# A change to a kernel

A Trainium2 kernel in raw Bass for eight cores. Each change is traced through the code before it is run; then its result is given, and at the end why.

## The inputs

From the reference program:

~~~python
kernel_name = 'mk_sandwich_d1_jaxref_1024_f8de48'
def setup_inputs(seed: int = 0):
    np.random.seed(seed)
    _w = jnp.asarray
    def _L0_attn_setup():
        import math
        import jax, jax.numpy as jnp
        import numpy as np
        NUM_HEAD = 16
        BLOCK_SIZE = 2048
        def get_slopes(n):
            def pow2(n):
                start = 2 ** (-2 ** (-(math.log2(n) - 3)))
                return [start * start ** i for i in range(n)]
            if math.log2(n).is_integer():
                return pow2(n)
            c = 2 ** math.floor(math.log2(n))
            return pow2(c) + get_slopes(2 * c)[0::2][:n - c]
        key = jax.random.key(seed)
        ks = jax.random.split(key, 5)
        B, T, C = (4, 2048, 1024)
        x = jax.random.normal(ks[0], (B, T, C), dtype=jnp.float32)
        Wq = 0.02 * jax.random.normal(ks[1], (C, C), dtype=jnp.float32)
        Wk = 0.02 * jax.random.normal(ks[2], (C, C), dtype=jnp.float32)
        Wv = 0.02 * jax.random.normal(ks[3], (C, C), dtype=jnp.float32)
        Wo = 0.02 * jax.random.normal(ks[4], (C, C), dtype=jnp.float32)
        return {'x': x, 'Wq': Wq, 'Wk': Wk, 'Wv': Wv, 'Wo': Wo}
    _L0_attn_in = _L0_attn_setup()
    def _L0_ffn_setup():
        import jax, jax.numpy as jnp
        import numpy as np
        E = 8
        TOP_K = 2
        LN_EPS = 1e-05
        def _layernorm(x, g, b):
            mu = jnp.mean(x, axis=-1, keepdims=True)
            var = jnp.var(x, axis=-1, keepdims=True)
            return (x - mu) * jax.lax.rsqrt(var + LN_EPS) * g + b
        key = jax.random.key(seed)
        ks = jax.random.split(key, 4)
        B, T, H, HF = (4, 2048, 1024, 2048)
        s_in = 1.0 / np.sqrt(H)
        s_hid = 1.0 / np.sqrt(HF)
        return {'x': jax.random.normal(ks[0], (B, T, H), dtype=jnp.float32), 'ln_g': jnp.ones((H,), dtype=jnp.float32), 'ln_b': jnp.zeros((H,), dtype=jnp.float32), 'rW': jax.random.normal(ks[1], (H, E), dtype=jnp.float32) * s_in, 'rb': jnp.zeros((E,), dtype=jnp.float32), 'W1': jax.random.normal(ks[2], (E, H, HF), dtype=jnp.float32) * s_in, 'b1': jnp.zeros((E, HF), dtype=jnp.float32), 'W2': jax.random.normal(ks[3], (E, HF, H), dtype=jnp.float32) * s_hid, 'b2': jnp.zeros((E, H), dtype=jnp.float32)}
    _L0_ffn_in = _L0_ffn_setup()
    _d = {
        "L0_attn_x": _L0_attn_in["x"],
        "L0_attn_Wq": _L0_attn_in["Wq"],
        "L0_attn_Wk": _L0_attn_in["Wk"],
        "L0_attn_Wv": _L0_attn_in["Wv"],
        "L0_attn_Wo": _L0_attn_in["Wo"],
        "L0_ffn_ln_g": _L0_ffn_in["ln_g"],
        "L0_ffn_ln_b": _L0_ffn_in["ln_b"],
        "L0_ffn_rW": _L0_ffn_in["rW"],
        "L0_ffn_rb": _L0_ffn_in["rb"],
        "L0_ffn_W1": _L0_ffn_in["W1"],
        "L0_ffn_b1": _L0_ffn_in["b1"],
        "L0_ffn_W2": _L0_ffn_in["W2"],
        "L0_ffn_b2": _L0_ffn_in["b2"],
    }
    _x0 = _d["L0_attn_x"]
    _d["L0_attn_x"] = jax.random.normal(jax.random.fold_in(jax.random.key(seed), 1), (8, 2048, 1024), dtype=_x0.dtype)
    del _x0
    return _d
~~~

## The kernel

This version passes the check below. Parts that the changes do not touch are left out, as marked.

~~~python
import math
import contextlib
import numpy as np
import concourse.bass as bass
import concourse.mybir as mybir
from concourse.bass_utils import run_bass_kernel_spmd
F32 = mybir.dt.float32
BF16 = mybir.dt.bfloat16
U8 = mybir.dt.uint8
I32 = mybir.dt.int32
U32 = mybir.dt.uint32
AF = mybir.ActivationFunctionType
# ... lines 13 to 15 left out
NH = 16
HD = 64
E = 8
HF = 2048
EPS = 1e-5
# ... lines 21 to 27 stand in the diff
    m = {}
    col = 0
    for h in range(NH):
        qw = QW[h]
        for qb in range(T // qw):
            qe = qb * qw + qw - 1
            for kb in range(qe // 128 + 1):
                m[(h, qb, kb)] = col
                col += 1
# ... lines 37 to 58 stand in the diff
AR_OB = 155648
# ... lines 60 to 66 stand in the diff
        return [start * start ** i for i in range(m)]
    if math.log2(n).is_integer():
# ... lines 69 to 71 left out
def build_core_program(T=2048):
    assert T == BLK
    TC = T // 128
    QC = T // 512
    NB = 23
    NCH = 4
    NTAB = E * NCH * 128
    FAR = 1 << 20
    ZROW = 520
    SLOTS = E * BLK
# ... lines 82 to 85 left out
    Wv = nc.dram_tensor("Wv", [C, C], F32, kind="ExternalInput").ap()
    Wo = nc.dram_tensor("Wo", [C, C], F32, kind="ExternalInput").ap()
    W1 = nc.dram_tensor("W1", [E, C, HF], F32, kind="ExternalInput").ap()
    W2 = nc.dram_tensor("W2", [E, HF, C], F32, kind="ExternalInput").ap()
    b2v = nc.dram_tensor("b2", [E, C], F32, kind="ExternalInput").ap()
    rWv = nc.dram_tensor("rW", [C, E], F32, kind="ExternalInput").ap()
    lgb = nc.dram_tensor("lgb", [128, 2 * CCH], F32, kind="ExternalInput").ap()
    b1r = nc.dram_tensor("b1r", [128, FCH * E], F32, kind="ExternalInput").ap()
    rbc = nc.dram_tensor("rbc", [128, E], F32, kind="ExternalInput").ap()
    amap, acols = _acol_map(T)
    alibi_in = nc.dram_tensor("alibi", [128, acols], F32, kind="ExternalInput").ap()
    nmask_in = nc.dram_tensor("nmask", [128, 128], BF16, kind="ExternalInput").ap()
    ident_in = nc.dram_tensor("ident", [128, 128], BF16, kind="ExternalInput").ap()
    tri_in = nc.dram_tensor("tri", [128, 256], BF16, kind="ExternalInput").ap()
    rtab_in = nc.dram_tensor("rtab", [128, RT_COLS], F32, kind="ExternalInput").ap()
# ... lines 101 to 107 stand in the diff
    w1rows = W1.rearrange("e c f -> (e c) f")
    w2d = nc.dram_tensor("w2d", [NTAB, 4096], BF16, kind="Internal").ap()
    steps = [(c, pi, kb) for c in range(QC) for pi in range(NH // 2) for kb in range(4 * c + 4)]
    S = len(steps)
    pair_end = {}
    for i, (c, pi, kb) in enumerate(steps):
        if kb == 4 * c + 3:
            pair_end[i] = c * 8 + pi
    NPAIR = QC * 8
    T_HID = 12
# ... lines 118 to 125 stand in the diff
        if n < 72:
            return (n - 40) // 8 % 3, 2, n % 8
        return (n - 72) // 8, 3, n % 8
    def half_slot(k):
        if k < 40:
            return k
        if k < 48:
# ... lines 133 to 141 stand in the diff
            n_kv += 1
            ev_no.append(n_kv)
    es = contextlib.ExitStack()
    with es:
        arena = es.enter_context(nc.sbuf_tensor("arena", [128, AR_TOTAL], U8))
        ar_base = nc.lookup_mloc(arena).addr
        def vt(name, shape, dtype, byte_off):
            return nc.alloc_sbuf_tensor_at(name, shape, dtype, offset=ar_base + byte_off)
        qT = [vt("qT%d" % i, [128, CCH * 512], BF16, AR_Q + i * 8192) for i in range(2)]
        kv_off = [AR_KV, AR_KV + KV_STEP, AR_KV + 2 * KV_STEP, AR_WP]
        kT = [vt("kT%d" % i, [128, CCH * 512], BF16, kv_off[i]) for i in range(QC)]
        vg = [vt("vg%d" % i, [128, 32 * RW], BF16, kv_off[i] + 8192) for i in range(QC)]
        lbr_s = vt("lbr_s", [128, CCH * 128], F32, kv_off[2])
        wp = [vt("wp%d" % i, [128, 4096], BF16, AR_WP + i * 8192) for i in range(6)]
        zTc = [vt("zTc%d" % i, [128, CCH * 512], BF16, off)
               for i, off in enumerate((AR_AT, AR_AT + 8192, AR_H, AR_X1))]
        xpp = vt("xpp", [128, 4096], F32, AR_XPP)
        z1pp = vt("z1pp", [128, 3072], BF16, AR_Z1)
# ... lines 160 to 167 stand in the diff
        zTl = vt("zTl", [128, 4 * C], BF16, AR_ZTL)
        zrow = vt("zrow", [128, 2 * ZROW], I32, AR_ZROW)
        zrowl = vt("zrowl", [128, 4 * ZROW], I32, AR_ZRL)
        hid = [vt("hid%d" % i, [128, FCH * 256], BF16, AR_HID + i * 8192) for i in range(2)]
        zT = [vt("zT%d" % i, [128, CCH * 256], BF16, AR_ZT + i * 4096) for i in range(2)]
        ob = [vt("ob%d" % i, [128, C], F32, AR_OB + i * 4096) for i in range(2)]
        zg = [vt("zg%d" % i, [128, 2 * ZROW], I32, AR_ZG + i * 8 * ZROW) for i in range(2)]
        tb = vt("tb", [128, 1024], F32, AR_TB)
        stF = vt("stF", [128, TC * 24], F32, AR_STF)
        ring = [vt("ring%d" % i, [128, 4096], BF16, AR_RING + i * 8192) for i in range(16)]
        accT = [vt("accT%d" % i, [128, 4 * C], F32, AR_RING + i * 16384) for i in range(4)]
        x1T = [vt("x1T%d" % i, [128, 4 * C], F32, AR_RING + 65536 + i * 16384) for i in range(4)]
        lgb_s = es.enter_context(nc.sbuf_tensor("lgb_s", [128, 2 * CCH], F32))
        rbc_s = es.enter_context(nc.sbuf_tensor("rbc_s", [128, E], F32))
        ident_s = es.enter_context(nc.sbuf_tensor("ident_s", [128, 128], BF16))
        tri_s = es.enter_context(nc.sbuf_tensor("tri_s", [128, 256], BF16))
        rtab_s = es.enter_context(nc.sbuf_tensor("rtab_s", [128, RT_COLS], F32))
        idtab_s = es.enter_context(nc.sbuf_tensor("idtab_s", [128, 17], I32))
        rW_s = es.enter_context(nc.sbuf_tensor("rW_s", [128, CCH * E], F32))
        rWg_s = es.enter_context(nc.sbuf_tensor("rWg_s", [128, CCH * E], BF16))
        b2_s = es.enter_context(nc.sbuf_tensor("b2_s", [8, C], BF16))
# ... lines 189 to 196 stand in the diff
        b1g = [es.enter_context(nc.sbuf_tensor("b1g%d" % i, [128, FCH], F32)) for i in range(2)]
        stP = es.enter_context(nc.sbuf_tensor("stP", [128, 128], F32))
        st3 = es.enter_context(nc.sbuf_tensor("st3", [128, TC * 40], F32))
        lgS = es.enter_context(nc.sbuf_tensor("lgS", [128, 4 * 64], F32))
        mskS = es.enter_context(nc.sbuf_tensor("mskS", [128, TC * 16], BF16))
        macS = es.enter_context(nc.sbuf_tensor("macS", [128, (TC + 1) * 8], BF16))
        slotF = es.enter_context(nc.sbuf_tensor("slotF", [128, TC * 2], F32))
        slotI = es.enter_context(nc.sbuf_tensor("slotI", [128, TC * 2], I32))
        ebS = es.enter_context(nc.sbuf_tensor("ebS", [128, NB], F32))
        zidx = es.enter_context(nc.sbuf_tensor("zidx", [128, 2 * NB], I32))
        widx1 = es.enter_context(nc.sbuf_tensor("widx1", [128, CCH * NB], I32))
        widx = es.enter_context(nc.sbuf_tensor("widx", [128, NCH * NB], I32))
        tokI = es.enter_context(nc.sbuf_tensor("tokI", [128, 2 * NB], I32))
        wv = es.enter_context(nc.sbuf_tensor("wv", [128, 4 * NB], F32))
        wsum = es.enter_context(nc.sbuf_tensor("wsum", [128, 2 * NB], F32))
        epsv = es.enter_context(nc.sbuf_tensor("epsv", [128, 1], F32))
        ps = es.enter_context(nc.psum_tensor("ps", [128, 8 * 512], F32))
        PB = [ps[:, i * 512:(i + 1) * 512] for i in range(8)]
        PBT = [ps[:, i * 512:(i + 1) * 512].bitcast(BF16) for i in range(8)]
# ... lines 216 to 222 stand in the diff
        s_z3out, s_z3in = sem("s_z3_store"), sem("s_z3_load")
        s_x1st = [sem("s_x1_store0"), sem("s_x1_store1")]
        s_accst = [sem("s_acc_store0"), sem("s_acc_store1")]
        s_pc = [sem("s_precast%d" % i) for i in range(4)]
        s_zi, s_zs = sem("s_zero_rows"), [sem("s_zscatter%d" % i) for i in range(6)]
        s_zg = [sem("s_zg0"), sem("s_zg1")]
        s_b1 = sem("s_b1_of_block")
        s_first = [sem("s_first%d" % i) for i in range(8)]
        s_ring = [sem("s_ring%d" % i) for i in range(16)]
        s_sca = [sem("s_scatter0"), sem("s_scatter1")]
        s_accl = [sem("s_acc_load%d" % i) for i in range(8)]
        s_x1l = [sem("s_x1_load%d" % i) for i in range(4)]
        s_y = sem("s_y_store")
        s_init, s_st0, s_rs0, s_z0 = sem("s_init"), sem("s_st0"), sem("s_rs0"), sem("s_z0")
# ... lines 237 to 245 stand in the diff
        s_mask, s_wd, s_rank, s_slot = sem("s_mask8"), sem("s_wdense"), sem("s_rank"), sem("s_slot")
        s_wT, s_wTc, s_b2, s_d8, s_cnt = sem("s_wT"), sem("s_wTc"), sem("s_b2mix"), sem("s_acc0"), sem("s_count")
        s_rb, s_rbr, s_rwg, s_zin = sem("s_rbias"), sem("s_rbias_done"), sem("s_rwg"), sem("s_zero_init")
        s_tab, s_tz, s_zTev, s_meta = sem("s_tables"), sem("s_tz"), sem("s_zTev"), sem("s_meta")
        s_h, s_gelu, s_w2r, s_o, s_ev = sem("s_h"), sem("s_gelu"), sem("s_w2_read"), sem("s_o"), sem("s_evict")
        s_fst, s_frs, s_ftmp, s_fout = sem("s_fst"), sem("s_frs"), sem("s_ftmp"), sem("s_fout")
        block = es.enter_context(nc.Block())
        def pair_rows(dram, tc, lo, hi):
            return dram[tc * 128:(tc + 2) * 128, lo:hi].rearrange("(two p) c -> p two c", p=128)
        def two(tile, lo):
            return tile[:, lo:lo + 2048].rearrange("p (two q) -> p two q", two=2)
# ... lines 257 to 266 left out
        def st(t, lo, hi):
            return st3[:, t * 40 + lo:t * 40 + hi]
        def zrow_slot(t):
            if t < T_HID:
# ... lines 271 to 286 stand in the diff
            for p in range(2, TC // 2):
                e.wait_ge(s_z0, 2 * p - 2)
# ... lines 289 to 292 left out
            e.wait_ge(s_zin, 1)
            e.dma_start(out=zsd[SLOTS:SLOTS + 128, :], in_=zrow_slot(1)).then_inc(s_zi, 16)
# ... lines 295 to 297 left out
            def x0_in(t):
                i, k = tile_sem(t)
                if t < 2:
                    e.wait_ge(s_z3out, 16)
# ... lines 302 to 327 stand in the diff
                    e.wait_ge(s_x1st[t % 2], 16 * (t // 2))
                e.dma_start(out=x1d[t * 128:(t + 1) * 128, :], in_=x1_slot(t)).then_inc(s_x1st[t % 2], 16)
            def acc_out(t):
                e.wait_ge(s_d8, t + 1)
                if t >= 2:
                    e.wait_ge(s_accst[t % 2], 16 * (t // 2))
                e.dma_start(out=accd[t * 128:(t + 1) * 128, :], in_=x1_slot(t)).then_inc(s_accst[t % 2], 16)
# ... lines 335 to 345 stand in the diff
                    e.dma_start(out=zTc[2][:, :], in_=zt3d[:, :]).then_inc(s_z3in, 16)
                if i == 200:
                    e.wait_ge(s_mm, 96)
                    for t in range(T_HID, TC):
                        x0_in(t)
                for t in range(T_HID):
                    if i == it_at[t] + 9:
                        x1_out(t)
                    if i == it_at[t] + 24:
                        acc_out(t)
                    if 2 <= t and i == it_at[t - 2] + 28:
                        x0_in(t)
            for i in range(4, 8):
                e.wait_ge(s_pv, 2 * S)
# ... lines 360 to 382 left out
        def precast(e, n):
# ... lines 384 to 386 left out
            dst = chunk_view(w2d, n).rearrange("p (fc h) -> p fc h", fc=4)
            src = W2[e_, j * 512:(j + 1) * 512, :].rearrange("(fc p) h -> p fc h", p=128)
            e.dma_start(out=dst, in_=src).then_inc(s_pc[n % 4], 16)
# ... lines 390 to 423 left out
        def pool_program(e):
# ... lines 425 to 430 left out
            e.dma_start(out=rW_s[:, :].rearrange("p (cc e) -> p cc e", cc=CCH),
                        in_=rWv.rearrange("(cc p) e -> p cc e", p=128)).then_inc(s_small, 16)
            e.dma_start(out=b2_s[:, :], in_=b2v[:, :]).then_inc(s_small, 16)
# ... lines 434 to 438 left out
            def zscatter(t):
# ... lines 440 to 442 left out
                for k in range(2):
                    e.indirect_dma_start(
                        out=zsd[:, :],
                        out_offset=bass.IndirectOffsetOnAxis(ap=slotI[:, 2 * t + k:2 * t + k + 1], axis=0),
                        in_=zrow_slot(t), in_offset=None).then_inc(s_zs[i], 16)
# ... lines 448 to 452 left out
            for i in range(N_SLOT):
# ... lines 454 to 457 left out
                if i == S + 2:
                    e.wait_ge(s_pv, 2 * S)
# ... lines 460 to 471 left out
            for i in range(4):
                e.wait_ge(s_pc[i], 16 * E)
            e.wait_ge(s_tab, 1)
            gather_z(e, 0)
            e.wait_ge(s_pv, 2 * S)
# ... lines 477 to 480 left out
            for i in range(2):
                e.wait_ge(s_x1st[i], 16 * (TC // 2))
                e.wait_ge(s_accst[i], 16 * (TC // 2))
            for i in range(4, 8):
                gather_w2(e, 1, i, last_row2)
            for b in range(NB):
                if b >= 1:
                    scatter_o(e, b - 1, 1)
                if b + 2 < NB:
                    gather_z(e, b + 2)
                    e.wait_ge(s_h, FCH * (b + 1))
# ... lines 492 to 494 left out
                if b + 2 < NB:
                    for i in range(4, 8):
                        if i < 7:
                            e.wait_ge(s_w2r, 3 * b + i - 3)
                        else:
                            e.wait_ge(s_o, 2 * b + 2)
# ... lines 501 to 507 stand in the diff
                if tc >= 2:
                    e.wait_ge(s_ev0, tc - 1)
                for cc in range(CCH):
                    ins = e.transpose(PT[tc % 2][:, cc * 128:(cc + 1) * 128],
                                      z1[:, cc * 128:(cc + 1) * 128], ident_s[:, :])
# ... lines 513 to 515 left out
            e.wait_ge(s_small, 32)
            e.wait_ge(s_rwg, 1)
            for cc in range(CCH):
                ins = e.matmul(PB[4][:, 0:E], lbr_s[:, cc * 128:(cc + 1) * 128],
                               rW_s[:, cc * E:(cc + 1) * E], start=(cc == 0), stop=(cc == CCH - 1))
            ins.then_inc(s_rb, 1)
            def proj_mm(n, cc, bank):
                kind, c, r = group(n)
# ... lines 524 to 531 left out
            for n in range(48):
                kind, c, r = group(n)
                if kind == 0 and r == 0:
# ... lines 535 to 537 left out
                if c == 0 and r % 4 == 0:
                    e.wait_ge(s_w[2 * kind + r // 4], 16)
                if n >= 6:
                    wait_evict(e, n - 6)
                for cc in range(CCH):
# ... lines 543 to 546 left out
                if n >= 16 and n % 4 == 2:
                    transpose0(8 + (n - 16) // 4)
# ... lines 549 to 554 stand in the diff
                n = 48 + k // 2
                if k % 2 == 0:
                    if n >= 50:
                        wait_evict(e, n - 2 if n < 68 else n - 1)
                    if n >= 68:
                        e.wait_ge(s_x1, 1 + max(t for t in range(T_HID) if it_at[t] < i))
                    if n == 72:
                        e.wait_ge(s_z3in, 16)
                for cc in range(4 * (k % 2), 4 * (k % 2) + 4):
                    ins = proj_mm(n, cc, half_bank(n))
                if k % 2 == 1:
                    ins.then_inc(s_mm, 1)
            def scores(i):
                c, pi, kb = steps[i]
                lo = max(0, kb - 4 * c) * 128
                for h in range(2):
# ... lines 571 to 574 left out
                    kc = pi * 512 + kb % 4 * 128
                    ins = e.matmul(PB[2 * (i % 2) + h][:, lo:512],
                                   kT[kb // 4][r0:r0 + 64, kc:kc + 128],
                                   qT[c % 2][r0:r0 + 64, pi * 512 + lo:pi * 512 + 512],
                                   start=True, stop=(kb < 4 * c), tile_position=tile)
                    if kb < 4 * c:
                        ins.then_inc(s_sc, 1)
                if kb >= 4 * c:
                    for h in range(2):
                        e.matmul(PB[2 * (i % 2) + h][:, lo:lo + 128], ident_s[:, :], nmask_s[:, :],
                                 start=False, stop=True).then_inc(s_sc, 1)
            def weighted(i):
                c, pi, kb = steps[i]
                g = c * 8 + pi
                lo = max(0, kb - 4 * c) * 128
                for h in range(2):
                    e.wait_ge(s_ex, 2 * i + h + 1)
# ... lines 592 to 600 stand in the diff
                    if t == 0:
# ... lines 602 to 608 stand in the diff
                        e.wait_ge(s_d8, T_HID)
                    if t < T_HID:
                        for n in range(66, 96):
                            if n in (66, 67) or half_slot(2 * (n - 48) + 1) < it_at[t]:
                                last = n
                        if t == 0:
                            wait_evict(e, 66)
                        wait_evict(e, last)
                b = bank_of(t)
                for cc in range(2 * q, 2 * q + 2):
                    lw = TrAttn[(t // 4) % 2][:, cc * 512 + (t % 4) * 128:cc * 512 + (t % 4) * 128 + 128]
                    for cs in range(2):
                        ins = e.matmul(PB[b + cs], lw, wo[cs][:, cc * 512:cc * 512 + 512],
                                       start=(cc == 0), stop=(cc == CCH - 1))
                if q == 3:
                    ins.then_inc(s_wo, 1)
            def turn(t):
                e.wait_ge(s_x1, t + 1)
                e.wait_ge(s_zp, t + 1)
                for cc in range(CCH):
                    ins = e.transpose(PBT[bank_of(t)][:, cc * 128:(cc + 1) * 128],
                                      zrow_slot(t)[:, cc * 64:(cc + 1) * 64].bitcast(BF16), ident_s[:, :])
                ins.then_inc(s_tr3, 1)
            def logits(t):
                e.wait_ge(s_zTr, t + 1)
                for cc in range(CCH):
                    ins = e.matmul(PB[bank_of(t)][:, 0:E], zTr_slot(t)[:, cc * 128:(cc + 1) * 128],
                                   rWg_s[:, cc * E:(cc + 1) * E],
                                   start=(cc == 0), stop=(cc == CCH - 1))
                ins.then_inc(s_lg, 1)
            def rank(t):
                b = bank_of(t)
                e.wait_ge(s_wd, t + 1)
                e.matmul(PB[b][:, 0:8], tri_s[:, 0:128], mskS[:, t * 16:t * 16 + 8],
                         start=True, stop=False)
                e.matmul(PB[b][:, 0:8], tri_s[:, 128:256], macS[:, t * 8:t * 8 + 8],
                         start=False, stop=True)
                e.transpose(PBT[b][0:8, 512:640], mskS[:, t * 16 + 8:t * 16 + 16],
                            ident_s[:, :]).then_inc(s_rank, 1)
            def b2_mix(t):
                e.wait_ge(s_slot, t + 1)
                if t < T_HID:
                    for n in range(66, 96):
                        if n in (66, 67) or half_slot(2 * (n - 48) + 1) < it_at[t] + 22:
                            last = n
                    wait_evict(e, last)
                for hs in range(2):
                    ins = e.matmul(PB[bank_of(t) + hs], wT_s[0:8, :], b2_s[0:8, hs * 512:(hs + 1) * 512],
                                   start=True, stop=True)
                ins.then_inc(s_b2, 1)
# ... lines 659 to 665 stand in the diff
                        out_proj(t, i - it_at[t])
                    if i == it_at[t] + 14:
                        turn(t)
                    if i == it_at[t] + 16:
                        logits(t)
                    if i == it_at[t] + 20:
                        rank(t)
                    if i == it_at[t] + 22:
# ... lines 674 to 704 left out
            for b in range(NB):
# ... lines 706 to 725 left out
                e.wait_ge(s_gelu, FCH * (b + 1))
                for h in range(2):
                    if b > 0:
                        e.wait_ge(s_ev, 2 * (b - 1) + h + 1)
                    for fc in range(FCH):
# ... lines 731 to 736 left out
                        for hs in range(2):
                            o = (fc % 4) * 1024 + hs * 512
                            ins = e.matmul(PB[2 * h + hs], hid[b % 2][:, fc * 256 + h * 128:fc * 256 + h * 128 + 128],
                                           ring[slot][:, o:o + 512],
                                           start=(fc == 0), stop=(fc == FCH - 1))
# ... lines 742 to 744 left out
        def rsqrt_rows(e, st):
            e.activation(st[:, 14:15], st[:, 13:14], AF.Ln, bias=epsv[:, 0:1], scale=1.0)
            e.drain()
# ... lines 748 to 761 stand in the diff
                evict_q(n, n % 6)
                if n in (1, 3):
# ... lines 764 to 769 stand in the diff
                for h in range(2):
                    e.wait_ge(s_sc, 2 * i + h + 1)
                    if i >= 4:
                        e.wait_ge(s_pv, 2 * (i - 4) + h + 1)
                    qw = QW[2 * pi + h]
                    for a in range(lo // qw * qw, 512, qw):
                        a0 = max(lo, a)
                        ac = amap[(2 * pi + h, (c * 512 + a) // qw, kb)]
                        ins = e.activation(slab[i % 4][:, h * 512 + a0:h * 512 + a + qw],
                                           PB[2 * (i % 2) + h][:, a0:a + qw], AF.Exp,
                                           bias=alibi_s[:, ac:ac + 1], scale=0.125)
# ... lines 781 to 800 left out
            def turned(t):
                e.wait_ge(s_tr3, t + 1)
                e.copy(zTr_slot(t), PBT[bank_of(t)][:, :]).then_inc(s_zTr, 1)
            for i in range(N_SLOT):
                if i < S:
                    exps(i)
                for t in range(T_HID):
                    if i == it_at[t] + 6:
                        rstd1(t)
                    if i == it_at[t] + 10:
                        rstd2(t)
                    if i == it_at[t] + 12:
                        rstd3(t)
                    if i == it_at[t] + 18:
# ... lines 815 to 821 stand in the diff
                    rstd1(k)
                if T_HID <= k - 1 < TC:
                    rstd2(k - 1)
# ... lines 825 to 830 left out
            for b in range(NB):
# ... lines 832 to 834 left out
                for fc in range(FCH):
                    e.wait_ge(s_h, FCH * b + fc + 1)
                    e.activation(hid[b % 2][:, fc * 256:(fc + 1) * 256], PB[4 + fc % 2][:, 0:256], AF.Gelu,
# ... lines 838 to 857 left out
        def tables(e):
# ... lines 859 to 912 left out
            v4 = tb[:, 664:664 + NB]
            e.tensor_scalar(same, same, float(FAR), None, ALU.mult)
            e.drain()
            e.scalar_tensor_tensor(v4, v3, float(C), same, ALU.mult, ALU.add)
            e.scalar_tensor_tensor(v3, v3, float(NCH * 128), same, ALU.mult, ALU.add)
            e.drain()
            e.tensor_tensor(widx1[:, :].rearrange("p (b j) -> p b j", j=CCH), bc(tb, 664, 664 + NB, CCH),
                            bc_mid(rtab_s, 120, 120 + CCH, NB), ALU.add)
            e.tensor_tensor(widx[:, :].rearrange("p (b j) -> p b j", j=NCH), bc(tb, 616, 616 + NB, NCH),
                            bc_mid(rtab_s, 114, 114 + NCH, NB), ALU.add)
            return e.drain()
# ... lines 924 to 937 stand in the diff
                e.wait_ge(s_x[(tc // 2) % 2], 16 * (tc // 4 + 1))
                row_stats(e, xb, sp).then_inc(s_st0, 1)
# ... lines 940 to 944 left out
            def evac0(tc):
                e.wait_ge(s_tr0, tc + 1)
                dst = zTc[tc // 4][:, :].rearrange(
                    "p (cc t) -> p cc t", cc=CCH)[:, :, (tc % 4) * 128:(tc % 4) * 128 + 128]
                e.tensor_copy(dst, PT[tc % 2][:, 0:1024].rearrange(
                    "p (cc q) -> p cc q", cc=CCH)).then_inc(s_ev0, 1)
# ... lines 951 to 953 left out
            norm0(2)
            evac0(1)
# ... lines 956 to 961 stand in the diff
            e.tensor_copy(lbr_s[:, :].rearrange("p (cc q) -> p cc q", q=128), bc(lgb_s, CCH, 2 * CCH, 128))
            e.drain().then_inc(s_rwg, 1)
            e.wait_ge(s_rb, 1)
            e.tensor_add(rbc_s[:, :], rbc_s[:, :], PB[4][:, 0:E])
            e.drain().then_inc(s_rbr, 1)
            def evict_kv(n, bank):
                kind, c, r = group(n)
                e.wait_ge(s_mm, n + 1)
                if kind == 1:
# ... lines 971 to 981 stand in the diff
            norm0(6)
# ... lines 983 to 987 left out
            for n in range(16, 48):
                evict_kv(n, n % 6)
                if n % 4 == 0:
                    norm0(8 + (n - 16) // 4)
                if n % 4 == 3:
# ... lines 993 to 1019 stand in the diff
                e.bn_stats(st(t, 0, 6), PB[b])
                e.bn_stats(st(t, 6, 12), PB[b + 1])
# ... lines 1022 to 1115 left out
            for i in range(N_SLOT):
# ... lines 1117 to 1122 left out
                for t in range(T_HID):
# ... lines 1124 to 1127 left out
                    if i == it_at[t] + 11:
                        d4(t)
                    if i == it_at[t] + 13:
                        d6(t)
                    if i == it_at[t] + 15:
                        d3(t)
                    if i == it_at[t] + 17:
                        d5(t)
                    if i == it_at[t] + 19:
                        d7(t)
                    if i == it_at[t] + 21:
                        slots(t)
                    if i == it_at[t] + 23:
# ... lines 1141 to 1151 stand in the diff
                if T_HID <= k - 1 < TC:
                    d2(k - 1)
# ... lines 1154 to 1161 left out
                if T_HID <= k - 4 < TC:
                    slots(k - 4)
                if T_HID <= k - 5 < TC - 1:
                    d8(k - 5)
            e.wait_ge(s_cnt, 1)
            tables(e).then_inc(s_tab, 1)
            d8(TC - 1)
            def affine(b):
                e.wait_ge(s_tz, b + 1)
                if b >= 2:
                    e.wait_ge(s_h, FCH * (b - 1))
                for cc in range(CCH):
                    e.tensor_scalar(zT[b % 2][:, cc * 256:(cc + 1) * 256],
                                    PT[cc // 4][:, (cc % 4) * 256:(cc % 4) * 256 + 256],
                                    lgb_s[:, cc:cc + 1], lgb_s[:, CCH + cc:CCH + cc + 1],
                                    ALU.mult, ALU.add)
                e.drain().then_inc(s_zTev, 1)
                e.tensor_tensor(b1x[:, :].rearrange("p (f e) -> p f e", e=E),
                                b1_s[:, :].rearrange("p (f e) -> p f e", e=E),
                                bc_mid(ehot, b * E, (b + 1) * E, FCH), ALU.mult)
# ... lines 1182 to 1242 left out
    for (h, qb, kb), col in amap.items():
# ... lines 1244 to 1277 left out
def kernel(L0_attn_x, L0_attn_Wq, L0_attn_Wk, L0_attn_Wv, L0_attn_Wo,
           L0_ffn_ln_g, L0_ffn_ln_b, L0_ffn_rW, L0_ffn_rb, L0_ffn_W1,
           L0_ffn_b1, L0_ffn_W2, L0_ffn_b2):
    T = 2048
# ... lines 1282 to 1285 left out
    lgb = np.ascontiguousarray(np.concatenate([lg, lb], axis=1))
    b1rr = np.ascontiguousarray(
        np.asarray(L0_ffn_b1, np.float32).reshape(E, FCH, 128).transpose(2, 1, 0).reshape(128, FCH * E))
    rbc = np.ascontiguousarray(np.broadcast_to(np.asarray(L0_ffn_rb, np.float32), (128, E)))
# ... lines 1290 to 1307 left out
~~~

## The check

Each version is built for the chip and then run in the instruction-level simulator with its race detector on. The run must end, and the outputs must be finite and agree with the reference within bounds. A version can fail by a data race, a semaphore race, a deadlock, NaN or inf, wrong values, a read of memory that it has not written, or a refusal by the build. The simulator fills memory that was never written with NaN and refuses most reads of bytes that still belong to an earlier tile.

## Change 1, to the kernel above

~~~diff
--- before.py
+++ after.py
@@ -21,7 +21,7 @@
 BLK = 2048
 CCH = C // 128
 FCH = HF // 128
-RW = 130
+RW = 192
 RT_COLS = 128
 QW = [128, 128, 256, 256] + [512] * 12
 def _acol_map(T):
@@ -37,22 +37,21 @@
     return m, col
 AR_Q = 0
 AR_KV = 16384
-KV_STEP = 16512
-AR_WP = 65920
-AR_H = 115072
-AR_P = 123264
-AR_AT = 131456
-AR_WO = 147840
-AR_STG = 164224
-AR_BCR = 176512
-AR_X1 = 180608
-AR_ZTR = 188800
-AR_ZROW = 190848
+KV_STEP = 20480
+AR_WP = 77824
+AR_H = 126976
+AR_P = 135168
+AR_AT = 143360
+AR_WO = 159744
+AR_STG = 176128
+AR_X1 = 184320
+AR_ZTR = 192512
+AR_ZROW = 194560
 AR_XPP = AR_WO
 AR_Z1 = AR_STG
 AR_X1L = AR_WP + 32768
 AR_ZTL = AR_H
-AR_ZRL = AR_STG
+AR_ZRL = AR_WP + 20480
 AR_RING = 0
 AR_HID = 131072
 AR_ZT = 147456
@@ -60,7 +59,7 @@
 AR_ZG = 163840
 AR_TB = 172544
 AR_STF = 176640
-AR_TOTAL = 195008
+AR_TOTAL = 198720
 def _slopes(n):
     def pow2(m):
         start = 2 ** (-(2 ** (-(math.log2(m) - 3))))
@@ -101,7 +100,6 @@
     idtab_in = nc.dram_tensor("idtab", [128, 17], I32, kind="ExternalInput").ap()
     y_out = nc.dram_tensor("y", [T, C], F32, kind="ExternalOutput").ap()
     zt3d = nc.dram_tensor("zt3d", [128, CCH * 512], BF16, kind="Internal").ap()
-    recd = nc.dram_tensor("recd", [QC * 8, 1024], F32, kind="Internal").ap()
     x1d = nc.dram_tensor("x1d", [T, C], F32, kind="Internal").ap()
     accd = nc.dram_tensor("accd", [T + 128, C], F32, kind="Internal").ap()
     zsd = nc.dram_tensor("zsd", [SLOTS + 128, ZROW], I32, kind="Internal").ap()
@@ -118,8 +116,8 @@
     it_at = [46 + 24 * t for t in range(T_HID)]
     N_SLOT = it_at[-1] + 26
     evict_at = {i + 2: g for i, g in pair_end.items()}
-    recip_at = {i + 7: g for i, g in pair_end.items()}
-    norm_at = {i + 13: g for i, g in pair_end.items()}
+    recip_at = {i + 3: g for i, g in pair_end.items()}
+    norm_at = {i + 5: g for i, g in pair_end.items()}
     def group(n):
         if n < 48:
             return n // 16, n % 16 // 8, n % 8
@@ -133,9 +131,11 @@
             return 56 + k - 40
         return 104 + 24 * ((k - 48) // 12) + (k - 48) % 12
     half_at = {half_slot(k): k for k in range(96)}
+    def by_act(n):
+        return group(n)[0] == 0 or 48 <= n < 68
     ev_no, n_q, n_kv = [], 0, 0
     for n in range(96):
-        if group(n)[0] == 0:
+        if by_act(n):
             n_q += 1
             ev_no.append(n_q)
         else:
@@ -160,8 +160,8 @@
         slab = [vt("slab%d" % i, [128, 1024], BF16, AR_P + i * 2048) for i in range(4)]
         TrAttn = [vt("TrAttn%d" % i, [128, CCH * 512], BF16, AR_AT + i * 8192) for i in range(2)]
         wo = [vt("wo%d" % i, [128, 4096], BF16, AR_WO + i * 8192) for i in range(2)]
-        stg = [vt("stg%d" % i, [128, 1024], F32, AR_STG + i * 4096) for i in range(3)]
-        bcR = [vt("bcR%d" % i, [128, 512], F32, AR_BCR + i * 2048) for i in range(2)]
+        num = [vt("num%d" % i, [128, 512], F32, AR_STG + i * 4096) for i in range(2)]
+        den = [vt("den%d" % i, [128, 512], F32, AR_STG + i * 4096 + 2048) for i in range(2)]
         x1_t = vt("x1t", [128, 2 * C], F32, AR_X1)
         x1_l = vt("x1l", [128, 4 * C], F32, AR_X1L)
         zTr = vt("zTr", [128, C], BF16, AR_ZTR)
@@ -189,8 +189,6 @@
         wT_s = es.enter_context(nc.sbuf_tensor("wT_s", [8, 128], BF16))
         alibi_s = es.enter_context(nc.sbuf_tensor("alibi_s", [128, acols], F32))
         nmask_s = es.enter_context(nc.sbuf_tensor("nmask_s", [128, 128], BF16))
-        rcin = [es.enter_context(nc.sbuf_tensor("rcin%d" % i, [128, 8], F32)) for i in range(2)]
-        rcout = [es.enter_context(nc.sbuf_tensor("rcout%d" % i, [128, 8], F32)) for i in range(2)]
         b1_s = es.enter_context(nc.sbuf_tensor("b1_s", [128, FCH * E], F32))
         b1x = es.enter_context(nc.sbuf_tensor("b1x", [128, FCH * E], F32))
         ehot = es.enter_context(nc.sbuf_tensor("ehot", [128, NB * E], F32))
@@ -216,7 +214,7 @@
         PT = [PBT[6], PBT[7]]
         def sem(name):
             return es.enter_context(nc.semaphore(name))
-        s_const, s_small = sem("s_const"), sem("s_small")
+        s_const, s_small, s_id = sem("s_const"), sem("s_small"), sem("s_ident")
         s_x = [sem("s_xa_load"), sem("s_xb_load")]
         s_w = [sem("s_w%d" % i) for i in range(8)]
         s_x0 = [sem("s_x0_load%d" % i) for i in range(6)]
@@ -237,9 +235,7 @@
         s_tr0, s_ev0 = sem("s_tr0"), sem("s_ev0")
         s_mm, s_evq, s_evk = sem("s_proj"), sem("s_evict_q"), sem("s_evict_kv")
         s_sc, s_ex, s_pv, s_stg = sem("s_score"), sem("s_exp"), sem("s_pv"), sem("s_stage")
-        s_dl = [sem("s_den_move0"), sem("s_den_move1")]
-        s_rcp, s_ml = sem("s_recip"), sem("s_attn")
-        s_rs, s_bcl = [sem("s_rec_store0"), sem("s_rec_store1")], [sem("s_rec_bcast0"), sem("s_rec_bcast1")]
+        s_ml = sem("s_attn")
         s_wo, s_e1, s_st1, s_a1, s_x1, s_st2 = sem("s_wo"), sem("s_wo_evict"), sem("s_st1"), sem("s_rstd1"), sem("s_x1"), sem("s_st2")
         s_a2, s_d3, s_a3, s_d3b, s_zp = sem("s_rstd2"), sem("s_var3"), sem("s_rstd3"), sem("s_zscale"), sem("s_zp")
         s_tr3, s_zTr, s_lg, s_d5, s_a5 = sem("s_tr3"), sem("s_zTr"), sem("s_logit"), sem("s_top2"), sem("s_exp2")
@@ -271,16 +267,22 @@
                 return zrow[:, (t % 2) * ZROW:(t % 2) * ZROW + ZROW]
             return zrowl[:, (t - T_HID) * ZROW:(t - T_HID + 1) * ZROW]
         def wait_evict(e, n):
-            e.wait_ge(s_evq if group(n)[0] == 0 else s_evk, ev_no[n])
+            e.wait_ge(s_evq if by_act(n) else s_evk, ev_no[n])
+        def v_of(c, r):
+            o = (r % 4 * 8 + r // 4 * 4) * RW
+            return vg[c][:, o:o + 4 * RW].rearrange("p (j h d) -> p j h d", h=3, d=64)[:, :, 0:3:2, :]
+        def v_ones(c):
+            return vg[c][:, :].rearrange("p (n r) -> p n r", r=RW)[:, :, 64:128]
         def chunk_view(dram, n):
             return dram[n * 128:(n + 1) * 128, :]
         def ring_of(b, i):
             return (b * 8 + i) % 16
         def sp_program(e):
+            e.dma_start(out=ident_s[:, :], in_=ident_in[:, :]).then_inc(s_id, 16)
             for p in range(2):
                 e.dma_start(out=two(xpp, (p % 2) * 2048),
                             in_=pair_rows(x_in, 2 * p, 0, C)).then_inc(s_x[p % 2], 16)
-            for dst, src in ((ident_s, ident_in), (lgb_s, lgb), (rbc_s, rbc), (alibi_s, alibi_in),
+            for dst, src in ((lgb_s, lgb), (rbc_s, rbc), (alibi_s, alibi_in),
                              (nmask_s, nmask_in), (tri_s, tri_in), (b1_s, b1r), (rtab_s, rtab_in),
                              (idtab_s, idtab_in)):
                 e.dma_start(out=dst[:, :], in_=src[:, :]).then_inc(s_const, 16)
@@ -302,26 +304,6 @@
                 elif t < T_HID:
                     e.wait_ge(s_accst[t % 2], 16 * (t // 2))
                 e.dma_start(out=x1_slot(t), in_=x_in[t * 128:(t + 1) * 128, :]).then_inc(s_x0[i], 16)
-            def den_move(g):
-                e.wait_ge(s_stg, 2 * g + 2)
-                if g >= 2:
-                    e.wait_ge(s_rcp, g - 1)
-                e.dma_start(out=rcin[g % 2][0:64, :], in_=stg[g % 3][64:65, 0:512].rearrange(
-                    "o (p q) -> o p q", q=8)).then_inc(s_dl[g % 2], 16)
-                e.dma_start(out=rcin[g % 2][64:128, :], in_=stg[g % 3][63:64, 512:1024].rearrange(
-                    "o (p q) -> o p q", q=8)).then_inc(s_dl[g % 2], 16)
-            def rec_out(g):
-                e.wait_ge(s_rcp, g + 1)
-                e.dma_start(out=recd[g:g + 1, :].rearrange("o (p q) -> (o p) q", q=8),
-                            in_=rcout[g % 2][:, :]).then_inc(s_rs[g % 2], 16)
-            def rec_in(g):
-                e.wait_ge(s_rs[g % 2], 16 * (g // 2 + 1))
-                if g >= 2:
-                    e.wait_ge(s_ml, 2 * (g - 1))
-                for h in range(2):
-                    e.dma_start(out=bcR[g % 2][h * 64:h * 64 + 64, :],
-                                in_=recd[g:g + 1, h * 512:h * 512 + 512].to_broadcast([64, 512])
-                                ).then_inc(s_bcl[g % 2], 16)
             def x1_out(t):
                 e.wait_ge(s_x1, t + 1)
                 if t >= 2:
@@ -335,11 +317,6 @@
             x0_in(0)
             x0_in(1)
             for i in range(N_SLOT):
-                if i in evict_at:
-                    den_move(evict_at[i])
-                if i in recip_at:
-                    rec_out(recip_at[i])
-                    rec_in(recip_at[i])
                 if i == 66:
                     e.wait_ge(s_z3out, 16)
                     e.wait_ge(s_mm, 72)
@@ -501,7 +478,7 @@
                         gather_w2(e, b + 2, i, last_row2)
             scatter_o(e, NB - 1, 1)
         def pe_program(e):
-            e.wait_ge(s_const, 16 * 9)
+            e.wait_ge(s_id, 16)
             def transpose0(tc):
                 z1 = z1pp[:, (tc % 3) * 1024:(tc % 3) * 1024 + 1024]
                 e.wait_ge(s_z0, tc + 1)
@@ -549,6 +526,7 @@
             e.wait_ge(s_evq, ev_no[15])
             e.wait_ge(s_evk, ev_no[47])
             e.wait_ge(s_ev0, TC)
+            e.wait_ge(s_const, 16 * 8)
             def half_bank(n):
                 return 6 + n % 2 if n < 68 else 7
             def proj_half(k, i):
@@ -592,9 +570,7 @@
                     if kb == 0 and g >= 1:
                         e.wait_ge(s_stg, 2 * (g - 1) + h + 1)
                     v0 = (kb % 4 * 8 + pi) * RW
-                    stat = vg[kb // 4][:, v0:v0 + 65] if h == 0 else vg[kb // 4][:, v0 + 1:v0 + 129]
-                    mtop = 65 if h == 0 else 128
-                    e.matmul(PB[4 + h][0:mtop, lo:512], stat, slab[i % 4][:, h * 512 + lo:h * 512 + 512],
+                    e.matmul(PB[4 + h][:, lo:512], vg[kb // 4][:, v0 + 64 * h:v0 + 64 * h + 128], slab[i % 4][:, h * 512 + lo:h * 512 + 512],
                              start=(kb == 0), stop=(kb == 4 * c + 3)).then_inc(s_pv, 1)
             def out_proj(t, q):
                 if q == 0:
@@ -602,7 +578,7 @@
                         e.wait_ge(s_w[6], 16)
                         e.wait_ge(s_w[7], 16)
                     if t % 4 == 0:
-                        e.wait_ge(s_ml, 16 * (t // 4 + 1))
+                        e.wait_ge(s_ml, 8 * (t // 4 + 1))
                     if 1 <= t <= T_HID - 1:
                         e.wait_ge(s_d8, t)
                     if t == TC - 1:
@@ -659,7 +635,9 @@
             for i in range(N_SLOT):
                 if i < S:
                     scores(i)
-                if 2 <= i < S + 2:
+                if 2 <= i < S + 2 and steps[i - 2][2] > 0:
+                    if steps[i - 2][2] == 1:
+                        weighted(i - 3)
                     weighted(i - 2)
                 for t in range(T_HID):
                     if it_at[t] <= i < it_at[t] + 4:
@@ -748,14 +726,18 @@
             return e.activation(st[:, 15:16], st[:, 14:15], AF.Exp, bias=0.0, scale=-0.5)
         def act_program(e):
             e.wait_ge(s_init, 1)
-            e.wait_ge(s_const, 16 * 9)
             def rstd0(tc):
                 e.wait_ge(s_st0, tc + 1)
                 rsqrt_rows(e, stP[:, (tc % 2) * 64:(tc % 2) * 64 + 18]).then_inc(s_rs0, 1)
             def evict_q(n, bank):
                 kind, c, r = group(n)
                 e.wait_ge(s_mm, n + 1)
-                e.copy(qT[c % 2][:, r * 512:(r + 1) * 512], PB[bank]).then_inc(s_evq, 1)
+                if kind == 2:
+                    e.copy(v_of(c, r), PB[bank].rearrange(
+                        "p (j h d) -> p j h d", h=2, d=64)).then_inc(s_evq, 1)
+                else:
+                    dst = qT[c % 2] if kind == 0 else kT[c]
+                    e.copy(dst[:, r * 512:(r + 1) * 512], PB[bank]).then_inc(s_evq, 1)
             for tc in range(6):
                 rstd0(tc)
             for n in range(16):
@@ -764,6 +746,7 @@
                     rstd0(6 + n // 2)
             for tc in range(8, TC):
                 rstd0(tc)
+            e.wait_ge(s_const, 16 * 8)
             def exps(i):
                 c, pi, kb = steps[i]
                 lo = max(0, kb - 4 * c) * 128
@@ -815,7 +798,7 @@
                         exp_top2(t)
                 if i in half_at and half_at[i] % 2 == 1:
                     n = 48 + half_at[i] // 2
-                    if group(n)[0] == 0:
+                    if by_act(n):
                         evict_q(n, 6 + n % 2 if n < 68 else 7)
             for k in range(T_HID, TC + 3):
                 if k < TC:
@@ -924,14 +907,10 @@
         def dve_program(e):
             e.memset(epsv[:, :], EPS)
             for c in range(QC - 1):
-                e.memset(vg[c][:, :].rearrange("p (n r) -> p n r", r=RW)[:, :, 64:65], 1.0)
+                e.memset(v_ones(c), 1.0)
             e.memset(macS[:, 0:8], 0.0)
             e.memset(zrow[:, :].bitcast(F32), 0.0)
             e.drain().then_inc(s_init, 1)
-            e.wait_ge(s_const, 16 * 9)
-            e.memset(zrow_slot(1)[:, 513:515].bitcast(F32), -1.0)
-            e.tensor_copy(zrow_slot(1)[:, 512:513], idtab_s[:, 16:17])
-            e.drain().then_inc(s_zin, 1)
             def norm0(tc):
                 xb = xpp[:, (tc % 4) * 1024:(tc % 4) * 1024 + 1024]
                 sp = stP[:, (tc % 2) * 64:(tc % 2) * 64 + 18]
@@ -956,6 +935,10 @@
             norm0(3)
             evac0(2)
             evac0(3)
+            e.wait_ge(s_const, 16 * 8)
+            e.memset(zrow_slot(1)[:, 513:515].bitcast(F32), -1.0)
+            e.tensor_copy(zrow_slot(1)[:, 512:513], idtab_s[:, 16:17])
+            e.drain().then_inc(s_zin, 1)
             e.wait_ge(s_small, 32)
             e.tensor_tensor(rWg_s[:, :].rearrange("p (cc e) -> p cc e", e=E),
                             rW_s[:, :].rearrange("p (cc e) -> p cc e", e=E), bc(lgb_s, 0, CCH, E), ALU.mult)
@@ -971,11 +954,9 @@
                     e.tensor_copy(kT[c][:, r * 512:(r + 1) * 512], PB[bank]).then_inc(s_evk, 1)
                 else:
                     if c == QC - 1 and r == 0:
-                        e.memset(vg[c][:, :].rearrange("p (n r) -> p n r", r=RW)[:, :, 64:65], 1.0)
+                        e.memset(v_ones(c), 1.0)
                         e.drain()
-                    o = (r % 4 * 8 + r // 4 * 4) * RW
-                    v4 = vg[c][:, o:o + 4 * RW].rearrange("p (j h d) -> p j h d", h=2, d=65)
-                    e.tensor_copy(v4[:, :, :, 0:64], PB[bank].rearrange(
+                    e.tensor_copy(v_of(c, r), PB[bank].rearrange(
                         "p (j h d) -> p j h d", h=2, d=64)).then_inc(s_evk, 1)
             norm0(4)
             norm0(5)
@@ -993,27 +974,22 @@
                     evac0(8 + (n - 16) // 4)
             def evict(g):
                 i = max(k for k in pair_end if pair_end[k] == g)
-                if g >= 3:
-                    e.wait_ge(s_ml, 2 * (g - 2))
                 e.wait_ge(s_pv, 2 * i + 1)
-                e.tensor_copy(stg[g % 3][0:65, 0:512], PB[4][0:65, :]).then_inc(s_stg, 1)
+                e.tensor_copy(num[g % 2][0:64, :], PB[4][0:64, :])
+                e.tensor_copy(den[g % 2][0:64, :], PB[4][64:128, :]).then_inc(s_stg, 1)
                 e.wait_ge(s_pv, 2 * i + 2)
-                e.tensor_copy(stg[g % 3][:, 512:1024], PB[5]).then_inc(s_stg, 1)
+                e.tensor_copy(num[g % 2][64:128, :], PB[5][64:128, :])
+                e.tensor_copy(den[g % 2][64:128, :], PB[5][0:64, :]).then_inc(s_stg, 1)
             def recip(g):
-                e.wait_ge(s_dl[g % 2], 32 * (g // 2 + 1))
-                if g >= 2:
-                    e.wait_ge(s_rs[g % 2], 16 * (g // 2))
-                e.reciprocal(rcout[g % 2][:, :], rcin[g % 2][:, :]).then_inc(s_rcp, 1)
+                e.drain()
+                e.reciprocal(den[g % 2][:, :], den[g % 2][:, :])
             def normalise(g):
-                e.wait_ge(s_bcl[g % 2], 32 * (g // 2 + 1))
                 c, pi = g // 8, g % 8
                 if c >= 2 and pi == 0:
                     e.wait_ge(s_wo, 4 * (c - 1))
                 e.drain()
-                for h in range(2):
-                    e.tensor_mul(TrAttn[c % 2][h * 64:h * 64 + 64, pi * 512:(pi + 1) * 512],
-                                 stg[g % 3][h * 64:h * 64 + 64, h * 512:h * 512 + 512],
-                                 bcR[g % 2][h * 64:h * 64 + 64, :]).then_inc(s_ml, 1)
+                e.tensor_mul(TrAttn[c % 2][:, pi * 512:(pi + 1) * 512], num[g % 2][:, :],
+                             den[g % 2][:, :]).then_inc(s_ml, 1)
             def d1(t):
                 b = bank_of(t)
                 e.wait_ge(s_wo, t + 1)
@@ -1141,11 +1117,8 @@
                         d8(t)
                 if i in half_at and half_at[i] % 2 == 1:
                     n = 48 + half_at[i] // 2
-                    if group(n)[0] > 0:
+                    if not by_act(n):
                         evict_kv(n, 6 + n % 2 if n < 68 else 7)
-            for g in range(NPAIR):
-                if g not in [norm_at[i] for i in norm_at if i < N_SLOT]:
-                    normalise(g)
             for k in range(T_HID, TC + 6):
                 if k < TC:
                     d1(k)
~~~

### Trace

1. The hunks, in order.
   - RW goes from 130 to 192.
   - Arena offsets move, AR_BCR goes, AR_ZRL moves to AR_WP + 20480, and AR_TOTAL becomes 198720.
   - `recd` is dropped. `recip_at` becomes +3 and `norm_at` +5.
   - `by_act` sends groups 48 to 67 to ScalarE; `ev_no` and `wait_evict` follow it.
   - stg/bcR become num/den, and rcin/rcout go.
   - `s_id` is added, `s_const` now counts 8, and six semaphore sets go.
   - `v_of` and `v_ones` are new; the den_move, rec_out and rec_in DMAs go.
   - PE: the first wait, a later s_const wait, a 128-row `weighted`, s_ml counts of 8, and kb=0 deferred.
   - ACT: `evict_q` for K and V, and a later s_const wait.
   - DVE: memsets, zrow constants, evict, recip and normalise; the tail normalise loop goes.

2. Arena layout.
   - vg takes 32*192*2 = 12288 B after kT's 8192, so 20480 = KV_STEP. Offsets are 16384, 36864 and 57344, ending at 77824 = AR_WP.
   - The fourth K/V sits at AR_WP, 77824 to 98304. wp is 6*8192 = 49152, ending at 126976 = AR_H.
   - H ends at 135168, P (4*2048) at 143360, AT at 159744, WO at 176128. STG is 8192, ending at 184320 = X1. X1 ends at 192512, ZTR at 194560, and ZROW adds 2*520*4 = 4160, giving 198720. This is exact.
   - z1pp is 6144 B at STG and fits in 8192.

3. SBUF total. The arena grows 3712 B. Freed are rcin and rcout, 4*32 = 128 B. The alibi table's column count follows from QW:
   - Two heads of width 128: sum of (qb+1) over 16 = 136 each, 272.
   - Two of width 256: qe//128+1 = 2,4..16, sum 72 each, 144.
   - Twelve of width 512: 4+8+12+16 = 40 each, 480.
   - Total 896 columns, 3584 B.

   Other tensors:
   - lgb 64, rbc 32, ident 256, tri 512, rtab 512, idtab 68, rW 256, rWg 128, b2 2048, wT 256, nmask 256
   - b1 512, b1x 512, ehot 736, b1g 128, stP 512, st3 2560, lgS 1024, mskS 512, macS 272
   - slotF 128, slotI 128, ebS 92, zidx 184, widx1 736, widx 368, tokI 184, wv 368, wsum 184, epsv 4

   These sum to about 13.5 KiB. With 3584 that is about 17.1 KB, and with the arena about 215,850 B. The Trainium skill's SBUF page gives 224 KiB less 16 KiB scratch, 208 KiB = 212,992 B. The sum needs exact bytes.

4. In bytes, cumulatively: 64, 96, 352, 864, 1376, 1444, 1700, 1828, 3876, 4132 (wT), 7716 (alibi), 7972 (nmask), 8484, 8996, 9732, 9860, 10372, 12932, 13956, 14468, 14740, 14868, 14996, 15088, 15272, 16008, 16376, 16560, 16928, 17112, 17116. Arena 198720 + 17116 = 215,836 B, 2,844 B above 212,992. The old version: 195008 + 17116 + 128 = 212,252, which is 740 B under. Does the usable size really stop at 208 KiB? The old total just below it would fit a kernel packed to that limit. Yet `alibi_s` of 896 columns depends on QW and on T = 2048, both printed. The skill page says "≈208 KiB usable after the DMA-descriptor scratch", and the kernel uses gpsimd DMAs, which need the ring.

5. The count is checked again for double counting. The left-out lines do not cover the allocation region between arena and `ps`: lines 160 to 167 and 189 to 196 stand in the diff. b1g: 2 * 16 * 4 = 128. ehot: 23*8*4 = 736. st3: 16*40*4 = 2560. widx1: 8*23*4 = 736. Each stands. wT_s is [8,128] BF16 = 256 and b2_s is 2048 on all partitions. Padding only adds. Views through `alloc_sbuf_tensor_at` take no new space. The excess of 2,844 B over the stated limit therefore holds, unless the scratch is smaller than the page's round figure.

6. V layout. `v_of` reshapes 4*192 columns to (j=2, 2 pairs? ) 768 = j*3*64, so j = 4, and `0:3:2` gives h = 0 and 2: [128,4,2,64]. The source 512 = 4*2*64 matches. Ones lie in 64:128. For h=0, v0 to v0+128 is V then ones: rows 0 to 63 numerator, 64 to 127 denominator. For h=1, v0+64 to v0+192 is ones then V. `evict` matches both. A partition-shifted copy starts at 64 and writes at 0, quadrant-aligned.

7. evict, recip, normalise for g: evict at i+2, recip i+3, normalise i+5. The shortest pair is 4 steps, so the next evict falls at i+6, after normalise on the same engine; num is double buffered as well. `recip` drains before reading den, normalise drains before multiplying. DVE order inside a slot is in left-out lines, but keys differ in slot. The second s_stg sits on a later den copy, after the PSUM num copy; does it cover the num read? The engine queue is strict FIFO by the PSUM page, and the old form had one copy. It stays a lesser question. The last norm slot is S-1+5 = 324, with S = 8*(4+8+12+16) = 320; N_SLOT = 310+26 = 336, so the removed tail loop loses nothing.

8. PE deferral: kb=0 runs at kb=1, one slot later, so slab i%4 is read at i+3; exps waits on s_pv of i-4, reached by then, since scores(i) precede. scores(i) rewrites banks 2*(i%2) under its own left-out waits. No cycle shows.

9. `s_id` covers ident before transposes. s_const counts 8 loads: lgb, rbc, alibi, nmask, tri, b1, rtab, idtab. PE's rbias matmul follows s_rwg, which DVE raises after s_const. by_act for 48 to 67 is used alike by ScalarE, DVE and `wait_evict`. The vg[3] ones memset at group c=3, r=0, kind 2 is n = 72+, still DVE. AR_ZRL at 98304 to 106624 lies after kT3/vg3 and before AR_X1L = 110592.

10. s_ml is 8 per c-chunk of pairs, and out_proj waits 8*(t//4+1), matching one increment per pair.

11. The printed waits and layouts in steps 6 to 10 show no certain fault, save the possible completion question in step 7. The space sum exceeds the page's 208 KiB by 2,844 B, and it would be met first, at allocation. The page marks that figure as approximate, and the arena was sized exactly rather than padded, so the scratch might be smaller in this build. On the printed lines a refusal for space is the forecast, with a pass as the main alternative.

Verdict before the run: the build refuses it (chance of passing: 40 in 100).

### Result

The version was refused by the build.

~~~text
AssertionError: ran out of SBUF while allocating tensor mskS (dt.bfloat16[128, 256]); need 512B, have 128B (base=229216, top=229344)
  line 1277, in kernel: nc = build_core_program(T)
  line 199, in build_core_program: mskS = es.enter_context(nc.sbuf_tensor("mskS", [128, TC * 16], BF16))
~~~

## Trying a fix

Steps 3 to 5 found this fault: `mskS` needs 512 B, with 128 B between base 229216 and top 229344. Padded to 32 B, `mskS` to `epsv` need 3264 B, so 3136 B are missing. One `num`/`den` pair suffices once `z1pp` moves to `AR_P`.

~~~diff
--- before.py
+++ after.py
@@ -45,9 +45,9 @@
 AR_WO = 159744
 AR_STG = 176128
-AR_X1 = 184320
-AR_ZTR = 192512
-AR_ZROW = 194560
+AR_X1 = 180224
+AR_ZTR = 188416
+AR_ZROW = 190464
 AR_XPP = AR_WO
-AR_Z1 = AR_STG
+AR_Z1 = AR_P
 AR_X1L = AR_WP + 32768
 AR_ZTL = AR_H
@@ -60,5 +60,5 @@
 AR_TB = 172544
 AR_STF = 176640
-AR_TOTAL = 198720
+AR_TOTAL = 194624
 def _slopes(n):
     def pow2(m):
@@ -161,6 +161,6 @@
         TrAttn = [vt("TrAttn%d" % i, [128, CCH * 512], BF16, AR_AT + i * 8192) for i in range(2)]
         wo = [vt("wo%d" % i, [128, 4096], BF16, AR_WO + i * 8192) for i in range(2)]
-        num = [vt("num%d" % i, [128, 512], F32, AR_STG + i * 4096) for i in range(2)]
-        den = [vt("den%d" % i, [128, 512], F32, AR_STG + i * 4096 + 2048) for i in range(2)]
+        num = vt("num", [128, 512], F32, AR_STG)
+        den = vt("den", [128, 512], F32, AR_STG + 2048)
         x1_t = vt("x1t", [128, 2 * C], F32, AR_X1)
         x1_l = vt("x1l", [128, 4 * C], F32, AR_X1L)
@@ -975,13 +975,14 @@
             def evict(g):
                 i = max(k for k in pair_end if pair_end[k] == g)
+                e.drain()
                 e.wait_ge(s_pv, 2 * i + 1)
-                e.tensor_copy(num[g % 2][0:64, :], PB[4][0:64, :])
-                e.tensor_copy(den[g % 2][0:64, :], PB[4][64:128, :]).then_inc(s_stg, 1)
+                e.tensor_copy(num[0:64, :], PB[4][0:64, :])
+                e.tensor_copy(den[0:64, :], PB[4][64:128, :]).then_inc(s_stg, 1)
                 e.wait_ge(s_pv, 2 * i + 2)
-                e.tensor_copy(num[g % 2][64:128, :], PB[5][64:128, :])
-                e.tensor_copy(den[g % 2][64:128, :], PB[5][0:64, :]).then_inc(s_stg, 1)
+                e.tensor_copy(num[64:128, :], PB[5][64:128, :])
+                e.tensor_copy(den[64:128, :], PB[5][0:64, :]).then_inc(s_stg, 1)
             def recip(g):
                 e.drain()
-                e.reciprocal(den[g % 2][:, :], den[g % 2][:, :])
+                e.reciprocal(den[:, :], den[:, :])
             def normalise(g):
                 c, pi = g // 8, g % 8
@@ -989,6 +990,6 @@
                     e.wait_ge(s_wo, 4 * (c - 1))
                 e.drain()
-                e.tensor_mul(TrAttn[c % 2][:, pi * 512:(pi + 1) * 512], num[g % 2][:, :],
-                             den[g % 2][:, :]).then_inc(s_ml, 1)
+                e.tensor_mul(TrAttn[c % 2][:, pi * 512:(pi + 1) * 512], num[:, :],
+                             den[:, :]).then_inc(s_ml, 1)
             def d1(t):
                 b = bank_of(t)
~~~

The arena loses 4096 B, against 3136 missing. `normalise(g)` runs at i+5 and the next `evict` at i+6 or later, with a drain, so one buffer holds. `slab` is first written after PE has waited for `s_ev0` at TC, so `z1pp` is dead by then. The late views end at 178176, below `AR_X1`. Faults in the rest of the change, hidden so far by the refusal, are the main risk. Chance of passing: 72 in 100.

The patched version deadlocked.

~~~text
DeadlockException: Deadlock detected!
simulate(): machine quiescent with 5 timeline(s) still parked — deadlock:
  Core 0: DVE waits for PE, PE waits for DVE.
  Core 0: DVE is stuck at I-15412 (EventSemaphore, just before kernel.py:992): s_wo (Sem192) is 3 and must be >= 4. PE I-3421 (Matmult, kernel.py:597) would add 1, but comes 99 instructions after I-3322, where PE is stuck; 12 more instructions would add to it.
  Core 0: PE is stuck at I-3322 (EventSemaphore, just before kernel.py:618): s_wdense (Sem209) is 2 and must be >= 3. DVE I-15434 (Drain, just before kernel.py:1077) would add 1, but comes 22 instructions after I-15412, where DVE is stuck; 13 more instructions would add to it.
[cut]
~~~

### A second try, on top of the first

The SBUF refusal is gone; another fault that it hid now shows. Sem192 is `s_wo`: DVE needs 4 and sees 3. Only `normalise` at c = 2, pi = 0 asks for 4, so this is pair 16. Its last step is 96 + 11 = 107, so the change's `i + 5` puts it in slot 112; `i + 13` gave 120. PE is held in `rank(2)`, slot 94 + 20 = 114, by `s_wdense` at 3, which DVE's `d7(2)` gives in slot 113, behind the blocked wait. `out_proj(3)` only runs in slots 118 to 121. Pair 24 repeats this: slot 207 + 5 = 212 asks for 8, but `out_proj(7)` needs `d8(6)` from slot 213. Those two pairs have to wait until DVE has supplied what the earlier projections need. Slot `i + 13` does that and keeps the rewrite guard.

~~~diff
--- before.py
+++ after.py
@@ -118,5 +118,5 @@
     evict_at = {i + 2: g for i, g in pair_end.items()}
     recip_at = {i + 3: g for i, g in pair_end.items()}
-    norm_at = {i + 5: g for i, g in pair_end.items()}
+    norm_at = {i + (13 if g >= 16 and g % 8 == 0 else 5): g for i, g in pair_end.items()}
     def group(n):
         if n < 48:
~~~

Pairs 16 and 24 are normalised in slots 120 and 220, after `d8(2)` in 117 and `d8(6)` in 213, so PE can reach `out_proj(3)` and `out_proj(7)`. The next `evict` calls fall in slots 121 and 225, so the single `num` and `den` still hold. No slot key repeats, and every pair is done before 336. A race or a value error not yet reached remains possible. Chance of passing: 79 in 100.

The patched version passed the check.

The run confirms that both faults are gone; it was not run on a chip. The patch cures both, and gives up the double buffer and the early multiply for two pairs. No run tested the added drain alone. "Only `normalise`" is false: `d1(3)` also asks for `s_wo` at 4, but comes later. That `d7` raises `s_wdense` rests on a left-out body.

## Why change 1 failed

Space comes first. The arena and every tensor after it share one partition budget, so growth is limited to what the earlier kernel left free, likely 448 B with sizes rounded to 32. The change added 3712 B to the arena and gave back only 128 B. The earlier kernel fitted because its `RW` of 130 kept `KV_STEP` at 16512.

The refusal hid a deadlock. From c = 2 on, the first pair of a chunk rewrites a `TrAttn` buffer that `out_proj` still reads, so `normalise` waits for 4 * (c - 1) projections. An in-order engine may wait only where it has already given everything that the other engine needs to get there. At `i + 13` the wait came after `d8` of the token tile before the last projection needed. The change moved it to `i + 5`, ahead of the DVE steps on which that projection depends.

On a chip. The build refuses this version, so no program exists and nothing reaches a chip.

The trace in hindsight. The forecast of a refusal was right, and steps 3 to 5 decided it: the 896 alibi columns and the 17116 B list recount exactly. Rounded sizes and the real limit likely make the excess 3136 B rather than 2844 B. The patched version saves 4096 B and is accepted.

Step 1 is false in "six semaphore sets go": four names go, `s_dl`, `s_rcp`, `s_rs` and `s_bcl`, seven semaphores in all. Step 3's "about 13.5 KiB" has the wrong unit: 17116 less 3584 is 13532 B, about 13.2 KiB; the byte list in step 4 is not affected.

The result settles the doubt in step 11 that the scratch might be smaller: the message's base less the listed tensors leaves more than 16 KiB.

Step 7 compared `normalise` only with the next `evict` and passed over its wait on `s_wo`. Step 8 looked for a cycle only around the deferred `weighted`. So step 11 is false in its "no certain fault": the first try's run ended in a deadlock at that wait, which single or double buffering of `num` does not alter.

Step 7's question whether the `s_stg` on a `den` copy covers the `num` read before it is settled for the check: the patched version keeps both pairs of copies in that order, and passes.

To carry over. When a change grows an arena in an almost full SBUF, add every per-partition tensor in bytes, likely rounded to 32, and compare with the allocator's limit; the old kernel's spare bytes are all the net growth allowed. When it also moves work to an earlier slot, take every wait inside that work and check that the engine has already given all that the awaited count depends on.
